# A change to a kernel

A Trainium2 kernel in raw Bass. Each change is traced through the code before it is run; then its result is given, and at the end why.

## The reference

~~~python
import numpy as np
import jax
import jax.numpy as jnp
def _softmax(x, axis=-1):
    return jax.nn.softmax(x, axis=axis)
def _gelu(x):
    return jax.nn.gelu(x, approximate=True)
def _silu(x):
    return jax.nn.silu(x)
def _sigmoid(x):
    return jax.nn.sigmoid(x)
def _layernorm(x, axis=-1, eps=1e-05):
    m = jnp.mean(x, axis=axis, keepdims=True)
    v = jnp.var(x, axis=axis, keepdims=True)
    return (x - m) / jnp.sqrt(v + eps)
def _scatter_add(tgt, idx, src, axis=0):
    return tgt.at[idx].add(src)
def _segment_sum(src, seg, n):
    return jax.ops.segment_sum(src, seg, n)
kernel_name = 'mk_adaln_d1_jaxref_r8_fbd7e8'
def setup_inputs(seed: int=0):
    np.random.seed(seed)
    _w = jnp.asarray
    def _L0_attn_setup():
        import jax, jax.numpy as jnp
        import numpy as np
        HIDDEN = 128
        HEADS = 16
        HEAD_DIM = HIDDEN // HEADS
        SPARSITY_RATIO = 0.5
        key = jax.random.key(seed)
        ks = jax.random.split(key, 6)
        B, S = (2, 256)
        lim = float(np.sqrt(6.0 / (HIDDEN + HIDDEN)))
        x = jax.random.normal(ks[0], (B, S, HIDDEN), dtype=jnp.float32)
        Wq = jax.random.uniform(ks[1], (HIDDEN, HIDDEN), minval=-lim, maxval=lim, dtype=jnp.float32)
        Wk = jax.random.uniform(ks[2], (HIDDEN, HIDDEN), minval=-lim, maxval=lim, dtype=jnp.float32)
        Wv = jax.random.uniform(ks[3], (HIDDEN, HIDDEN), minval=-lim, maxval=lim, dtype=jnp.float32)
        Wo = jax.random.uniform(ks[4], (HIDDEN, HIDDEN), minval=-lim, maxval=lim, dtype=jnp.float32)
        bo = jnp.zeros((HIDDEN,), dtype=jnp.float32)
        adaptive_threshold = jnp.asarray(0.1, dtype=jnp.float32)
        return {'x': x, 'Wq': Wq, 'Wk': Wk, 'Wv': Wv, 'Wo': Wo, 'bo': bo, 'adaptive_threshold': adaptive_threshold}
    _L0_attn_in = _L0_attn_setup()
    def _L0_ffn_setup():
        import jax, jax.numpy as jnp
        import numpy as np
        B, T, C, H, E = (1, 32, 128, 256, 8)
        STD = 0.02
        key = jax.random.key(seed)
        ks = jax.random.split(key, 8)
        f32 = jnp.float32
        return {'x': jax.random.normal(ks[0], (B, T, C), f32), 'up': jax.random.normal(ks[1], (E, H, C), f32) * STD, 'gate': jax.random.normal(ks[2], (E, H, C), f32) * STD, 'down': jax.random.normal(ks[3], (E, C, H), f32) * STD, 'router': jax.random.normal(ks[4], (E, C), f32) * STD, 'w_up_s': jax.random.normal(ks[5], (H, C), f32) * STD, 'w_gate_s': jax.random.normal(ks[6], (H, C), f32) * STD, 'w_down_s': jax.random.normal(ks[7], (C, H), f32) * STD}
    _L0_ffn_in = _L0_ffn_setup()
    _L0_c = _w((lambda *s: np.random.randn(*s).astype(np.float32) * 0.05)(2, 128))
    _L0_wmod = _w((lambda *s: np.random.randn(*s).astype(np.float32) * 0.05)(128, 6 * 128) * 128 ** (-0.5))
    _d = {'L0_attn_x': _L0_attn_in['x'], 'L0_attn_Wq': _L0_attn_in['Wq'], 'L0_attn_Wk': _L0_attn_in['Wk'], 'L0_attn_Wv': _L0_attn_in['Wv'], 'L0_attn_Wo': _L0_attn_in['Wo'], 'L0_attn_bo': _L0_attn_in['bo'], 'L0_attn_adaptive_threshold': _L0_attn_in['adaptive_threshold'], 'L0_ffn_up': _L0_ffn_in['up'], 'L0_ffn_gate': _L0_ffn_in['gate'], 'L0_ffn_down': _L0_ffn_in['down'], 'L0_ffn_router': _L0_ffn_in['router'], 'L0_ffn_w_up_s': _L0_ffn_in['w_up_s'], 'L0_ffn_w_gate_s': _L0_ffn_in['w_gate_s'], 'L0_ffn_w_down_s': _L0_ffn_in['w_down_s'], 'L0_c': _L0_c, 'L0_wmod': _L0_wmod}
    _x0 = _d['L0_attn_x']
    _d['L0_attn_x'] = jax.random.normal(jax.random.fold_in(jax.random.key(seed), 1), (2, 1024, 128), dtype=_x0.dtype)
    del _x0
    return _d
def reference(L0_attn_x, L0_attn_Wq, L0_attn_Wk, L0_attn_Wv, L0_attn_Wo, L0_attn_bo, L0_attn_adaptive_threshold, L0_ffn_up, L0_ffn_gate, L0_ffn_down, L0_ffn_router, L0_ffn_w_up_s, L0_ffn_w_gate_s, L0_ffn_w_down_s, L0_c, L0_wmod):
    def _L0_attn_ref(x, Wq, Wk, Wv, Wo, bo, adaptive_threshold):
        import jax, jax.numpy as jnp
        import numpy as np
        HIDDEN = 128
        HEADS = 16
        HEAD_DIM = HIDDEN // HEADS
        SPARSITY_RATIO = 0.5
        B, S, _ = x.shape
        H, D = (HEADS, HEAD_DIM)
        q = (x @ Wq.T).reshape(B, S, H, D).transpose(0, 2, 1, 3)
        k = (x @ Wk.T).reshape(B, S, H, D).transpose(0, 2, 1, 3)
        v = (x @ Wv.T).reshape(B, S, H, D).transpose(0, 2, 1, 3)
        scores = jnp.einsum('bhqd,bhkd->bhqk', q, k) / jnp.sqrt(jnp.asarray(D, x.dtype))
        k_keep = max(1, int(S * (1.0 - SPARSITY_RATIO)))
        topv = jax.lax.top_k(scores, k_keep)[0]
        kth = topv[..., -1:]
        thr = jnp.clip(adaptive_threshold, 0.0, 1.0)
        keep = (scores >= kth) & (scores >= thr)
        neg_inf = jnp.asarray(-jnp.inf, scores.dtype)
        masked = jnp.where(keep, scores, neg_inf)
        attn = jax.nn.softmax(masked, axis=-1)
        out = jnp.einsum('bhqk,bhkd->bhqd', attn, v)
        out = out.transpose(0, 2, 1, 3).reshape(B, S, H * D)
        return out @ Wo.T + bo
    def _L0_ffn_ref(x, up, gate, down, router, w_up_s, w_gate_s, w_down_s):
        import jax, jax.numpy as jnp
        import numpy as np
        B, T, C, H, E = (1, 32, 128, 256, 8)
        STD = 0.02
        b, t, c = x.shape
        x_ = x.reshape(b * t, c)
        logits = x_ @ router.T
        idx = jnp.argmax(logits, axis=-1)
        onehot = jax.nn.one_hot(idx, router.shape[0], dtype=x.dtype)
        u = jnp.einsum('bc,ehc->ebh', x_, up)
        g = jnp.einsum('bc,ehc->ebh', x_, gate)
        h = jax.nn.silu(g) * u
        ye = jnp.einsum('ebh,ech->ebc', h, down)
        y = jnp.einsum('ebc,be->bc', ye, onehot)
        ys = jax.nn.silu(x_ @ w_gate_s.T) * (x_ @ w_up_s.T) @ w_down_s.T
        return (y + ys).reshape(b, t, c)
    x = L0_attn_x
    mod = (_silu(L0_c) @ L0_wmod).reshape(L0_c.shape[0], 6, 1, -1)
    sa, ca, ga, sb, cb, gb = (mod[:, 0], mod[:, 1], mod[:, 2], mod[:, 3], mod[:, 4], mod[:, 5])
    ga = (2 * (ga >= 0) - 1) * jnp.maximum(jnp.abs(ga), 0.25)
    gb = (2 * (gb >= 0) - 1) * jnp.maximum(jnp.abs(gb), 0.25)
    h = _layernorm(x, axis=-1) * (1 + ca) + sa
    x = x + ga * _L0_attn_ref(h, L0_attn_Wq, L0_attn_Wk, L0_attn_Wv, L0_attn_Wo, L0_attn_bo, L0_attn_adaptive_threshold)
    h = _layernorm(x, axis=-1) * (1 + cb) + sb
    x = x + gb * _L0_ffn_ref(h, L0_ffn_up, L0_ffn_gate, L0_ffn_down, L0_ffn_router, L0_ffn_w_up_s, L0_ffn_w_gate_s, L0_ffn_w_down_s)
    return x
_drawn_inputs = setup_inputs
def setup_inputs(seed=0):
    import zlib
    import numpy as np
    out = dict(_drawn_inputs(seed))
    spreads = {'L0_attn_bo': (0.0, 0.324)}
    factors = {'L0_ffn_up': 8.0,
     'L0_ffn_gate': 8.0,
     'L0_ffn_down': 8.0,
     'L0_ffn_router': 8.0,
     'L0_ffn_w_up_s': 8.0,
     'L0_ffn_w_gate_s': 8.0,
     'L0_ffn_w_down_s': 8.0}
    for name, (base, spread) in spreads.items():
        noise = np.random.default_rng([zlib.crc32(name.encode()), seed]).standard_normal(out[name].shape)
        drawn = base * np.exp(spread * noise) if base else spread * noise
        out[name] = jnp.asarray(drawn.astype(out[name].dtype))
    for name, factor in factors.items():
        out[name] = (out[name] * factor).astype(out[name].dtype)
    return out
~~~

## The kernel

This version passes the check below. Parts that the changes do not touch are left out, as marked.

~~~python
import concourse.bass as bass
from concourse import mybir
from contextlib import ExitStack
F32 = mybir.dt.float32
BF16 = mybir.dt.bfloat16
I32 = mybir.dt.int32
ACT = mybir.ActivationFunctionType
ALU = mybir.AluOpType
AX = mybir.AxisListType
P = 128
B, S, C = 2, 1024, 128
H, D = 16, 8
QT = S // P
# ... lines 14 to 17 left out
E, F = 8, 256
FB = F // P
# ... lines 20 to 26 left out
VW = 32
CHUNK = 512
CT = CHUNK // P
EPS = 1e-5
# ... lines 31 to 37 stand in the diff
BISECT = 36
def prepare(nc, T, x, wq, wk, wv, wo, bo, thr, up, gate, down, router, up_s, gate_s, down_s, c_in, wmod, qk_aug):
    sem = T.sem
    loads = sem("prep_loads"); att_loads = sem("prep_att_loads"); cload = sem("prep_c_load"); consts = sem("prep_consts")
    chain_p = sem("prep_chain_pool")
    silu_done = sem("prep_silu"); mod_ready = sem("prep_mod_ready"); mod_done = sem("prep_mod_done")
    wt_ready = sem("prep_wt_ready"); wt_done = sem("prep_wt_done")
    chain = sem("prep_chain_dve"); chain_a = sem("prep_chain_act")
    x_loaded = [sem(f"prep_x_loaded{n}") for n in range(2)]
    var_ready = sem("prep_var"); std_ready = sem("prep_std"); xhat_ready = sem("prep_xhat")
    xt_ready = sem("prep_xt"); ht_ready = sem("prep_ht")
# ... lines 49 to 54 left out
    NCH = B * S // CHUNK
    with nc.Block() as block:
        @block.sync
        def _(sp):
            for b in range(B):
                sp.dma_start(T.cT[:, b:b + 1], c_in[b, :].rearrange("(c o) -> c o", o=1)).then_inc(cload, 16)
            sp.dma_start(T.wmod[:, :], wmod).then_inc(cload, 16)
            sp.dma_start(T.borow[:, :], bo.rearrange("(a n) -> a n", a=1)).then_inc(cload, 16)
            sp.dma_start(T.thr0[:, :], thr.partition_broadcast(P)).then_inc(cload, 16)
            sp.dma_start(T.x[:, 0:CT, :], x[0:CHUNK, :].rearrange("(t p) c -> p t c", p=P)).then_inc(x_loaded[0], 16)
            for n, w in enumerate((wq, wk, wv, wo)):
                sp.dma_start(nat[:, n, :], w).then_inc(att_loads, 16)
            sp.dma_start(T.x[:, CT:, :], x[CHUNK:, :].rearrange("(t p) c -> p t c", p=P)).then_inc(x_loaded[1], 16)
            n = 4
            for w, ws in ((gate, gate_s), (up, up_s)):
                sp.dma_start(nat[:, n:n + E * FB, :], w.rearrange("e (f p) c -> p (e f) c", p=P)).then_inc(loads, 16)
                sp.dma_start(nat[:, n + E * FB:n + (E + 1) * FB, :], ws.rearrange("(f p) c -> p f c", p=P)).then_inc(loads, 16)
                n += (E + 1) * FB
            sp.dma_start(nat[:, n:n + E * FB, :].rearrange("p (e f) n -> p e (f n)", e=E), down.rearrange("e c h -> c e h")).then_inc(loads, 16)
            sp.dma_start(nat[:, n + E * FB:n + (E + 1) * FB, :].rearrange("p f n -> p (f n)"), down_s).then_inc(loads, 16)
            sp.dma_start(T.rt_nat[:, :], router).then_inc(loads, 16)
            for ch in range(NCH):
                for w in range(2):
                    sp.wait_ge(tp_done, ch * 2 + w + 1)
                    for j in range(REP):
# ... lines 80 to 82 left out
                        sp.dma_start(dst, T.qkT[:, w * PARTS + part, :]).then_inc(stored[w], 16)
# ... lines 84 to 86 left out
        def _(pool):
            n = [0]
            def link(ins):
                n[0] += 1
                ins.then_inc(chain_p, 1)
                pool.wait_ge(chain_p, n[0])
# ... lines 93 to 122 left out
            for ch in range(NCH):
                pool.wait_ge(parts_ready, (ch + 1) * CT)
                b, t0 = ch * CHUNK // S, (ch % (S // CHUNK)) * CT
# ... lines 126 to 131 left out
        def _(act):
            act.wait_ge(cload, 80)
            act.activation(T.sc[:, :], T.cT[:, :], ACT.Silu).then_inc(silu_done, 1)
            act.wait_ge(consts, 2)
            for ch in range(NCH):
                act.wait_ge(var_ready, ch + 1)
                act.activation(T.std[:, :], T.mv[:, :, 1], ACT.Sqrt, bias=T.epsc[:, 0:1]).then_inc(std_ready, 1)
                for t in range(CT):
# ... lines 140 to 145 left out
                    act.activation(T.qkp[:, t, 0, :], T.pA[:, (g % 2) * 512:(g % 2) * 512 + 2 * C], ACT.Copy).then_inc(part1, 1)
                    act.activation(T.V[:, b * H:(b + 1) * H, tt, :],
                                   T.pA[:, (g % 2) * 512 + 2 * C:(g % 2) * 512 + 3 * C].rearrange("p (h d) -> p h d", d=D),
                                   ACT.Copy).then_inc(v_done, 1)
                for w in range(2):
# ... lines 151 to 153 left out
                    act.activation(T.qkT[:, w * PARTS:(w + 1) * PARTS, :],
                                   T.pUW_b[:, w * 2048:w * 2048 + PARTS * CHUNK].rearrange("p (a n) -> p a n", a=PARTS),
                                   ACT.Copy).then_inc(tp_done, 1)
        @block.vector
        def _(dve):
            def done(ins, s, value):
                ins.then_inc(s, 1)
                dve.wait_ge(s, value)
            n = [0]
            def link(ins):
                n[0] += 1
                ins.then_inc(chain, 1)
                dve.wait_ge(chain, n[0])
            dve.wait_ge(cload, 80)
            link(dve.tensor_scalar(T.thrc[:, :], T.thr0[:, :], 0.0, 1.0, ALU.max, ALU.min))
            link(dve.tensor_scalar(T.negthr[:, :], T.thrc[:, :], -1.0, None, ALU.mult))
            dve.wait_ge(mod_ready, 1)
# ... lines 171 to 183 stand in the diff
                src = T.pO if k % 2 == 0 else T.pM
                if k == 0:
                    dve.tensor_scalar(T.wT[:, 0:C], src[:, 0:C], float(D) ** -0.5, None, ALU.mult)
                    dve.tensor_copy(T.wT[:, C:4 * C], src[:, C:4 * C]).then_inc(wt_done, 1)
                else:
                    dve.tensor_copy(T.wT[:, 4 * k * C:(4 * k + m) * C], src[:, 0:m * C]).then_inc(wt_done, 1)
            dve.wait_ge(wt_ready, groups + 1)
            dve.tensor_copy(T.rT[:, :], T.pO[:, 0:E]).then_inc(wt_done, 1)
            for ch in range(NCH):
                b = ch * CHUNK // S
                dve.wait_ge(x_loaded[min(ch, 1)], 16)
                if ch:
                    dve.wait_ge(std_ready, ch)
# ... lines 197 to 202 left out
                dve.wait_ge(std_ready, ch + 1)
# ... lines 204 to 208 left out
                if ch:
                    dve.wait_ge(xt_ready, ch)
# ... lines 211 to 213 left out
                last.then_inc(xhat_ready, 1)
                dve.wait_ge(xt_ready, ch + 1)
                if ch:
                    dve.wait_ge(qkv_ready, ch * CT)
                dve.tensor_scalar(T.hT[:, :], T.pO[:, :], T.mod[:, B + b:B + b + 1], T.mod[:, b:b + 1],
                                  ALU.mult, ALU.add).then_inc(ht_ready, 1)
                for t in range(CT):
# ... lines 221 to 224 left out
                    done(dve.tensor_tensor(T.rem[:, :], src, T.qkp[:, t, 0, :], ALU.subtract), qkv_used, g + 1)
                    link(dve.tensor_copy(T.qkp[:, t, 1, :], T.rem[:, :]))
                    done(dve.tensor_tensor(T.qkp[:, t, 2, :], T.rem[:, :], T.qkp[:, t, 1, :], ALU.subtract), parts_ready, g + 1)
        @block.tensor
        def _(pe):
            pe.wait_ge(cload, 80)
# ... lines 231 to 241 stand in the diff
            for k in range(groups):
                if k == 0:
                    pe.wait_ge(att_loads, 4 * 16)
# ... lines 245 to 248 left out
                dst = T.pO if k % 2 == 0 else T.pM
# ... lines 250 to 253 left out
            nc.tensor.transpose(T.pO[:, 0:E], T.rt_nat[:, :], T.ident[0:E, 0:E]).then_inc(wt_ready, 1)
            pe.wait_ge(wt_done, groups + 1)
            for ch in range(NCH):
                pe.wait_ge(xhat_ready, ch + 1)
                if ch:
                    pe.wait_ge(ht_ready, ch)
                for t in range(CT):
                    last = nc.tensor.transpose(T.pO[:, t * P:(t + 1) * P], T.xhat[:, t, :], T.ident[:, :])
                last.then_inc(xt_ready, 1)
                pe.wait_ge(ht_ready, ch + 1)
                for t in range(CT):
# ... lines 265 to 267 left out
                    nc.tensor.matmul(T.pA[:, (g % 2) * 512:(g % 2) * 512 + 3 * C], T.hT[:, t * P:(t + 1) * P],
                                     T.wT[:, 0:3 * C], start=True, stop=True).then_inc(qkv_ready, 1)
# ... lines 270 to 278 left out
def attention(nc, T, qk_aug):
    sem = T.sem
# ... lines 281 to 297 left out
    chain, chain_p = sem("search_chain"), sem("search_chain_pool")
# ... lines 299 to 324 left out
    with nc.Block() as block:
        @block.sync
        def _(sp):
# ... lines 328 to 335 left out
            def body(i):
                more_a = not static(i) or i < PAIRS - 1
                if b_tile(i, LAG):
                    if not (static(i) and i == 2):
                        sp.wait_ge(p_ready, (i - 2) * SLOTS)
                    load(T.QB[0:KROWS, 1, :], 0, 2 * i - 3, b_load[1])
                    load(T.KB[0:KROWS, 1, :], 1, 2 * i - 3, b_load[1])
                    aux(1)
                if more_a:
                    load_a(i, 0)
                if searches(i):
                    if b_tile(i, LAG):
                        sp.wait_ge(p_ready, (i - 2) * SLOTS + QT)
                    load(T.QB[0:KROWS, 0, :], 0, 2 * i - 2, b_load[0])
                    load(T.KB[0:KROWS, 0, :], 1, 2 * i - 2, b_load[0])
                if scores(i):
                    if searches(i):
                        sp.wait_ge(t_final, i)
                    for w, dst in ((1, T.KS), (0, T.QS)):
                        for e in range(2):
                            load(dst[0:KROWS, e, :], w, 2 * i + e, s_load)
                if searches(i):
                    sp.wait_ge(rows_copied, i)
                    aux(0)
                if more_a:
                    load_a(i, 1)
# ... lines 362 to 366 left out
        def _(pool):
# ... lines 368 to 385 left out
            def body(i):
                links = [0]
                def link(ins):
                    links[0] += 1
                    ins.then_inc(chain_p, 1)
                    pool.wait_ge(chain_p, (i - 1) * POOL_LINKS + links[0])
# ... lines 392 to 471 left out
        def _(act):
# ... lines 473 to 477 left out
            def body(i):
# ... lines 479 to 516 left out
        def _(dve):
            def done(ins, s, value):
                ins.then_inc(s, 1)
                dve.wait_ge(s, value)
# ... lines 521 to 619 left out
            def body(i):
                for n in range(SLOTS):
                    if searches(i):
                        search(i, n, 0)
                    if scores(i):
                        g = i * SLOTS + n
                        dve.wait_ge(a_ready, g + 1)
                        if not (static(i) and g < 4):
                            dve.wait_ge(a_counted, g - 3)
                        dve.tensor_scalar(T.Sc[:, n % 4, :], T.pA[:, :], 1.0, None, ALU.mult, ALU.max,
                                          accum_out=T.M[:, n:n + 1]).then_inc(a_copied, 1)
                    bt = b_tile(i, n)
                    if bt and bt[2] == 3 and not (static(i) and bt[0] < QT):
                        finish_o(head_before(i, n))
                    if searches(i):
                        search(i, n, 1)
                    if bt:
                        g, e, t = bt
                        dve.wait_ge(e_ready, g + 1)
                        dve.wait_ge(u_ready, g + 1)
                        dve.scalar_tensor_tensor(T.E[:, n % 4, :], T.pU[:, :], 0.0, T.E[:, n % 4, :],
                                                 ALU.is_ge, ALU.mult).then_inc(p_ready, 1)
                    if n == 0 and searches(i - 1):
                        take_rows(i - 1)
                    if searches(i):
                        search(i, n, 2)
# ... lines 646 to 648 left out
        def _(pe):
# ... lines 650 to 674 left out
            def search(i, n):
                if n == 1:
# ... lines 677 to 679 left out
                    F = T.Fb[:, :].rearrange("p (e t) -> p e t", e=2)
# ... lines 681 to 745 left out
            def body(i):
# ... lines 747 to 791 left out
                        search(i, n)
            iterations(pe, body)
            products(last_i, LAG)
# ... lines 795 to 826 stand in the diff
                    last = pool.tensor_copy(T.ast[:, t, :].rearrange("p (h d) -> p h d", d=D),
                                            T.attn[:, b * H:(b + 1) * H, t0 + t, :])
# ... lines 829 to 879 stand in the diff
                link(dve.tensor_tensor(T.rs[:, :], T.rs[:, :], T.std[:, :], ALU.add))
# ... lines 881 to 980 stand in the diff
            return ctx.enter_context(nc.sbuf_tensor(name, shape, dt))
        self.ident = sb("ident", [P, P], F32)
        self.ident_b = sb("ident_b", [P, P], BF16)
# ... lines 984 to 990 left out
        self.epsc = sb("epsc", [P, 1], F32)
        self.half = sb("half", [P, 2], F32)
        self.osel = sb("osel", [P, 2, D + 1], F32)
        self.thr0 = sb("thr0", [P, 1], F32)
# ... lines 995 to 1001 stand in the diff
        self.V = sb("V", [P, HEADS, QT, D], F32)
        self.Qtok = sb("Qtok", [P, HEADS, QT, PARTS, D], BF16)
        self.attn = sb("attn", [P, HEADS, QT, D], F32)
# ... lines 1005 to 1008 left out
        self.bn = sb("bn", [P, CT, 6], F32)
        self.mv = sb("mv", [P, CT, 2], F32)
        self.veps = sb("veps", [P, CT], F32)
        self.std = sb("std", [P, CT], F32)
        self.rs = sb("rs", [P, CT], F32)
        self.xhat = sb("xhat", [P, CT, C], F32)
        self.hT = sb("hT", [P, CHUNK], F32)
        self.borow = sb("borow", [1, C], F32)
        ps = ctx.enter_context(nc.psum_tensor("ps", [P, 4096], F32))
        self.pA, self.pU, self.pW = ps[:, 0:1024], ps[:, 1024:2048], ps[:, 2048:3072]
        self.pO, self.pM = ps[:, 3072:3584], ps[:, 3584:4096]
        self.pUW_b, self.pM_b = ps[:, 1024:3072].bitcast(BF16), ps[:, 3584:4096].bitcast(BF16)
        self.sem = lambda name: ctx.enter_context(nc.semaphore(name))
def place_prepare(T, nc, ctx):
    def sb(name, shape, dt):
        return ctx.enter_context(nc.sbuf_tensor(name, shape, dt))
    T.nat = sb("nat", [P, NWT, C], F32)
# ... lines 1026 to 1032 stand in the diff
    T.rt_nat = sb("rt_nat", [E, C], F32)
def place_attention(T, nc, ctx):
    def sb(name, shape, dt):
        return ctx.enter_context(nc.sbuf_tensor(name, shape, dt))
    T.QA = sb("QA", [P, 2, S], BF16)
    T.KA = sb("KA", [P, 2, S], BF16)
    T.QS = sb("QS", [P, 2, S], BF16)
    T.KS = sb("KS", [P, 2, S], BF16)
    T.E = sb("E", [P, 4, S], F32)
    T.Sc = sb("Sc", [P, 4, S], F32)
    T.Ss = sb("Ss", [P, S], F32)
    T.Wm = sb("Wm", [P, S], F32)
    T.junk_a = sb("junk_a", [P, 4, S], BF16)
    T.junk_a2 = sb("junk_a2", [P, S], BF16)
    T.M = sb("M", [P, SLOTS], F32)
    T.Mp = sb("Mp", [P, SLOTS], F32)
    T.cnt = sb("cnt", [P, SLOTS], F32)
    T.Fb = sb("Fb", [P, SLOTS], BF16)
    T.st = sb("st", [P, SLOTS, 3], BF16)
    T.posF = sb("posF", [P, SLOTS], F32)
    T.Sel = sb("Sel", [P, QT, 2, CAP], BF16)
    T.SelT = sb("SelT", [P, S], BF16)
    T.QG = sb("QG", [P, 2, QT, KROWS], BF16)
    T.gs = sb("gs", [P, 3], F32)
    T.sl = sb("sl", [P, 1], F32)
    T.dt = sb("dt", [P, 1], F32)
    T.nd = sb("nd", [P, 1], F32)
    T.ns = sb("ns", [P, 1], F32)
    T.Mq = sb("Mq", [P, SLOTS], F32)
    T.tc = sb("tc", [P, len(DAMP) + 1], F32)
    T.sg = sb("sg", [P, len(DAMP)], F32)
    T.c1 = sb("c1", [P, 1], F32)
    T.W8 = sb("W8", [P, 8], F32)
    T.h8 = sb("h8", [P, 8], F32)
    T.ix = sb("ix", [P, 1], F32)
    T.kth = sb("kth", [P, 1], F32)
    T.t3 = sb("t3", [P, PARTS], BF16)
    T.bad = sb("bad", [P, 3], F32)
    T.badb = sb("badb", [P, 1], BF16)
    T.flag = sb("flag", [P, 1], I32)
    T.Tt = sb("Tt", [P, SLOTS], F32)
    T.X = sb("X", [P, 2, SLOTS], F32)
    T.RP = sb("RP", [P, 2 * 2 * PARTS * QT], BF16)
    T.Osb = sb("Osb", [P, CHUNK], F32)
    T.rl = sb("rl", [P, QT], F32)
    T.mp0 = sb("mp0", [P, 1], F32)
    T.sk = sb("sk", [P, 1], F32)
    T.z8 = sb("z8", [P, 8], F32)
    T.cf = sb("cf", [P, 1], F32)
    T.junk_d = sb("junk_d", [P, S], BF16)
    T.lo = sb("lo", [P, 1], F32)
    T.mid = sb("mid", [P, 1], F32)
    T.stp = sb("stp", [P, 1], F32)
    T.Qc = sb("Qc", [KROWS, P], BF16)
    T.rowsT = sb("rowsT", [2 * 2 * PARTS * QT, P], BF16)
def place_feed_forward(T, nc, ctx):
    def sb(name, shape, dt):
# ... lines 1090 to 1101 stand in the diff
    T.hm = sb("hm", [P, E, FB, CHUNK], F32)
    T.ohT = sb("ohT", [E, CHUNK], BF16)
def build(nc, x, wq, wk, wv, wo, bo, thr, up, gate, down, router, up_s, gate_s, down_s, c_in, wmod, out, qk_aug):
    with ExitStack() as kept:
        T = Places(nc, kept)
# ... lines 1107 to 1132 left out
~~~

## The check

Each version is built for the chip and then run in the instruction-level simulator with its race detector on. The run must end, and the outputs must be finite and agree with the reference within bounds. A version can fail by a data race, a semaphore race, a deadlock, NaN or inf, wrong values, a read of memory that it has not written, or a refusal by the build. The simulator fills memory that was never written with NaN and refuses most reads of bytes that still belong to an earlier tile.

## Change 1, to the kernel above

~~~diff
--- before.py
+++ after.py
@@ -31,7 +31,6 @@
 NWT = 4 + 3 * (E + 1) * FB
 POOL_LINKS = 35
 LAG = 4
-FF_LINKS = 17
 DAMP = [1.0, 1.0, 0.6, 0.9, 0.5]
 SLOPE = 2.5066 / S / 4.5 / 2
 SLACK = 2.0 ** -21
@@ -171,13 +170,14 @@
             link(dve.tensor_copy(T.mod[:, :], T.pO[:, 0:6 * B]))
             for m in (1, 4):
                 link(dve.tensor_scalar(T.mod[:, m * B:(m + 1) * B], T.mod[:, m * B:(m + 1) * B], 1.0, None, ALU.add))
-            g = T.gates[:, :]
-            link(dve.tensor_copy(g, T.pM[:, 0:2 * B * C]))
-            link(dve.scalar_tensor_tensor(T.gabs[:, :], g, -1.0, g, ALU.mult, ALU.max))
-            link(dve.tensor_scalar(g, g, 0.0, 2.0, ALU.is_ge, ALU.mult))
-            link(dve.tensor_scalar(T.gabs[:, :], T.gabs[:, :], 0.25, None, ALU.max))
-            link(dve.tensor_scalar(g, g, -1.0, None, ALU.add))
-            dve.tensor_tensor(g, g, T.gabs[:, :], ALU.mult).then_inc(mod_done, 1)
+            link(dve.tensor_copy(T.gates[:, :], T.pM[:, 0:B * C]))
+            for g, size in ((T.mod[:, 5 * B:6 * B], T.gabs[:, 0:B]), (T.gates[:, :], T.gabs[:, B:B + B * C])):
+                link(dve.scalar_tensor_tensor(size, g, -1.0, g, ALU.mult, ALU.max))
+                link(dve.tensor_scalar(g, g, 0.0, 2.0, ALU.is_ge, ALU.mult))
+                link(dve.tensor_scalar(size, size, 0.25, None, ALU.max))
+                link(dve.tensor_scalar(g, g, -1.0, None, ALU.add))
+                link(dve.tensor_tensor(g, g, size, ALU.mult))
+            dve.sem_inc(mod_done, 1)
             for k in range(groups):
                 dve.wait_ge(wt_ready, k + 1)
                 m = min(4, NWT - 4 * k)
@@ -231,11 +231,9 @@
             pe.wait_ge(silu_done, 1)
             for m in range(6):
                 nc.tensor.matmul(T.pO[:, m * B:(m + 1) * B], T.wmod[:, m * C:(m + 1) * C], T.sc[:, :], start=True, stop=True)
-            for k, m in enumerate((2, 5)):
-                for b in range(B):
-                    last = nc.tensor.matmul(T.pM[:, (k * B + b) * C:(k * B + b + 1) * C],
-                                            T.sc[:, b:b + 1].broadcast_to([P, P]), T.wmod[:, m * C:(m + 1) * C],
-                                            start=True, stop=True)
+            for b in range(B):
+                last = nc.tensor.matmul(T.pM[:, b * C:(b + 1) * C], T.sc[:, b:b + 1].broadcast_to([P, P]),
+                                        T.wmod[:, 2 * C:3 * C], start=True, stop=True)
             last.then_inc(mod_ready, 1)
             pe.wait_ge(mod_done, 1)
             pe.wait_ge(consts, 2)
@@ -795,32 +793,28 @@
             gather_o(HEADS - 1)
 def feed_forward(nc, T, out):
     sem = T.sem
-    at_ready = sem("ff_attn"); att_ready = sem("ff_attnT_ready"); att_copied = sem("ff_attnT")
-    pr_ready = sem("ff_proj"); x1_ready = sem("ff_x1"); var_ready = sem("ff_var"); std_ready = sem("ff_std")
-    xhat_ready = sem("ff_xhat"); xt_ready = sem("ff_xt"); ht_ready = sem("ff_ht")
-    lg_ready = sem("ff_logits"); oh_ready = sem("ff_onehot"); ohT_ready = sem("ff_ohT"); ohT_done = sem("ff_ohT_done")
-    ohb_ready = sem("ff_ohb_ready"); mask_done = sem("ff_mask_done")
-    xe_ready = sem("ff_xe"); xe_used = sem("ff_xe_used"); gu_ready = sem("ff_gu"); silu_done = sem("ff_silu")
-    h_ready = sem("ff_h"); hm_ready = sem("ff_hm"); y_ready = sem("ff_y"); y_done = sem("ff_y_done")
-    out_done = sem("ff_out"); chain = sem("ff_chain")
+    at_ready, att_ready, att_copied = sem("ff_attn"), sem("ff_attnT_ready"), sem("ff_attnT")
+    pr_ready, x1_ready, var_ready, std_ready = sem("ff_proj"), sem("ff_x1"), sem("ff_var"), sem("ff_std")
+    xhat_ready, xt_ready, ht_ready = sem("ff_xhat"), sem("ff_xt"), sem("ff_ht")
+    lg_ready, oh_ready, ohT_ready, ohT_done = sem("ff_logits"), sem("ff_onehot"), sem("ff_ohT"), sem("ff_ohT_done")
+    ohb_ready, mask_done, xe_ready, xe_used = sem("ff_ohb_ready"), sem("ff_mask_done"), sem("ff_xe"), sem("ff_xe_used")
+    silu_done, h_ready, hm_ready = sem("ff_silu"), sem("ff_h"), sem("ff_hm")
+    sh_ready, sh_silu, sh_h = sem("ff_shared"), sem("ff_shared_silu"), sem("ff_shared_h")
+    y_ready, ys_ready, yt_ready, y_done = sem("ff_y"), sem("ff_y_scaled"), sem("ff_y_tokens"), sem("ff_y_done")
+    out_done, chain, primed = sem("ff_out"), sem("ff_chain"), sem("ff_primed")
     NCH = B * S // CHUNK
-    LN = FF_LINKS
-    def loop(eng, body):
-        body(0)
-        with eng.Fori(1, NCH) as c:
-            body(c)
+    ATT, PROJ, NORM, XT, ROUTE, ONEHOT = 1, 2, 3, 5, 6, 7
     with nc.Block() as block:
         @block.sync
         def _(sp):
-            def body(c):
+            for c in range(NCH):
                 sp.wait_ge(y_done, c + 1)
-                sp.dma_start(out[bass.ds(c * CHUNK, CHUNK), :].rearrange("(t p) c -> p t c", p=P), T.x2[:, :, :]).then_inc(out_done, 16)
-            loop(sp, body)
+                sp.dma_start(out[c * CHUNK:(c + 1) * CHUNK, :].rearrange("(t p) c -> p t c", p=P), T.x2[:, :, :]).then_inc(out_done, 16)
             sp.wait_ge(out_done, NCH * 16)
         @block.gpsimd
         def _(pool):
             for c in range(NCH):
-                b, t0 = c // 2, (c % 2) * CT
+                b, t0 = c * CT // QT, c * CT % QT
                 if c:
                     pool.wait_ge(att_ready, c)
                 for t in range(CT):
@@ -829,51 +823,74 @@
                 last.then_inc(at_ready, 1)
         @block.scalar
         def _(act):
-            for c in range(NCH):
+            def copy_att(c):
                 act.wait_ge(att_ready, c + 1)
                 if c:
                     act.wait_ge(pr_ready, c)
                 act.activation(T.attT[:, :], T.pO[:, :], ACT.Copy).then_inc(att_copied, 1)
+            def std(c):
                 act.wait_ge(var_ready, c + 1)
                 act.activation(T.std[:, :], T.mv[:, :, 1], ACT.Sqrt, bias=T.epsc[:, 0:1]).then_inc(std_ready, 1)
+                if c:
+                    act.wait_ge(primed, c)
+                act.activation(T.prime[:, 0:1], T.epsc[:, 0:1], ACT.Silu).then_inc(primed, 1)
+            def copy_onehot(c):
                 act.wait_ge(ohT_ready, c + 1)
                 if c:
                     act.wait_ge(ohb_ready, c * E)
                 act.activation(T.ohT[:, :], T.pM[0:E, :], ACT.Copy).then_inc(ohT_done, 1)
-                for e in range(E):
-                    act.wait_ge(ohb_ready, c * E + e + 1)
-                    if c and e == 0:
-                        act.wait_ge(hm_ready, c)
-                    act.activation(T.mask[:, e, :], (T.pM if e % 2 else T.pO)[:, :], ACT.Copy).then_inc(mask_done, 1)
-                for k in range(2):
-                    act.wait_ge(gu_ready, 2 * c + k + 1)
-                    if c and k == 0:
-                        act.wait_ge(h_ready, 2 * c)
-                    act.activation(T.sg2[:, k, :], T.pA[:, :], ACT.Silu).then_inc(silu_done, 1)
+            def mask(c, e):
+                act.wait_ge(ohb_ready, c * E + e + 1)
+                act.activation(T.mask[:, c % 2, e, :], T.pW[:, (e % 2) * 512:(e % 2 + 1) * 512], ACT.Copy).then_inc(mask_done, 1)
+            copy_att(0)
+            std(0)
+            copy_onehot(0)
+            mask(0, 0)
+            mask(0, 1)
+            for c in range(NCH):
+                for s in range(E):
+                    if s + 2 < E:
+                        mask(c, s + 2)
+                    if c + 1 < NCH:
+                        if s == ATT:
+                            copy_att(c + 1)
+                        if s == NORM:
+                            std(c + 1)
+                        if s == ONEHOT:
+                            copy_onehot(c + 1)
+                act.wait_ge(xe_used, (c + 1) * E)
+                act.activation(T.sg2[:, 0, :], T.pA[:, :], ACT.Silu).then_inc(silu_done, 1)
+                for f in range(FB):
+                    act.wait_ge(sh_ready, FB * c + f + 1)
+                    if c:
+                        act.wait_ge(sh_h, FB * (c - 1) + f + 1)
+                    act.activation(T.sg2[:, 1, f * 512:(f + 1) * 512], (T.pA if f else T.pW)[:, 0:512], ACT.Silu).then_inc(sh_silu, 1)
+                if c + 1 < NCH:
+                    mask(c + 1, 0)
+                    mask(c + 1, 1)
         @block.vector
         def _(dve):
+            n = [0]
             def done(ins, s, value):
                 ins.then_inc(s, 1)
                 dve.wait_ge(s, value)
-            for c in range(NCH):
-                b = c // 2
-                n = [c * LN]
-                def link(ins):
-                    n[0] += 1
-                    ins.then_inc(chain, 1)
-                    dve.wait_ge(chain, n[0])
+            def link(ins):
+                n[0] += 1
+                done(ins, chain, n[0])
+            def residual(c):
+                b, x1 = c * CT // QT, T.x1[:, c % 2, :, :]
                 dve.wait_ge(pr_ready, c + 1)
                 pr = T.pM[:, :].rearrange("p (t c) -> p t c", c=C)
-                if c:
-                    dve.wait_ge(y_done, c)
-                link(dve.tensor_tensor(T.x1[:, :, :], pr, T.gates[:, b * C:(b + 1) * C].unsqueeze(1).broadcast_to([P, CT, C]), ALU.mult))
-                done(dve.tensor_tensor(T.x1[:, :, :], T.x1[:, :, :], T.x[:, c * CT:(c + 1) * CT, :], ALU.add), x1_ready, c + 1)
-                for t in range(CT):
-                    link(dve.bn_stats(T.bn[:, t, :], T.x1[:, t, :]))
+                link(dve.tensor_tensor(x1, pr, T.gates[:, b * C:(b + 1) * C].unsqueeze(1).broadcast_to([P, CT, C]), ALU.mult))
+                done(dve.tensor_tensor(x1, x1, T.x[:, c * CT:(c + 1) * CT, :], ALU.add), x1_ready, c + 1)
+                for t in range(CT):
+                    last = dve.bn_stats(T.bn[:, t, :], T.x1[:, c % 2, t, :])
+                link(last)
                 for t in range(CT):
                     last = dve.bn_aggr(T.mv[:, t, :], T.bn[:, t, :])
                 link(last)
-                done(dve.tensor_scalar(T.veps[:, :], T.mv[:, :, 1], EPS, None, ALU.add), var_ready, c + 1)
+                dve.tensor_scalar(T.veps[:, :], T.mv[:, :, 1], EPS, None, ALU.add).then_inc(var_ready, 1)
+            def norm(c):
                 dve.wait_ge(std_ready, c + 1)
                 link(dve.reciprocal(T.rs[:, :], T.std[:, :]))
                 link(dve.tensor_tensor(T.rs[:, :], T.rs[:, :], T.veps[:, :], ALU.mult))
@@ -881,100 +898,184 @@
                 link(dve.tensor_scalar(T.rs[:, :], T.rs[:, :], 0.5, None, ALU.mult))
                 link(dve.reciprocal(T.rs[:, :], T.rs[:, :]))
                 for t in range(CT):
-                    last = dve.tensor_scalar(T.xhat[:, t, :], T.x1[:, t, :], T.mv[:, t, 0:1], T.rs[:, t:t + 1], ALU.subtract, ALU.mult)
+                    last = dve.tensor_scalar(T.xhat[:, t, :], T.x1[:, c % 2, t, :], T.mv[:, t, 0:1], T.rs[:, t:t + 1],
+                                             ALU.subtract, ALU.mult)
                 last.then_inc(xhat_ready, 1)
+            def modulate(c):
+                b = c * CT // QT
                 dve.wait_ge(xt_ready, c + 1)
-                dve.tensor_scalar(T.hT[:, :], T.pO[:, :], T.mod[:, 4 * B + b:4 * B + b + 1], T.mod[:, 3 * B + b:3 * B + b + 1],
-                                       ALU.mult, ALU.add).then_inc(ht_ready, 1)
+                dve.tensor_scalar(T.hT2[:, c % 2, :], T.pO[:, :], T.mod[:, 4 * B + b:4 * B + b + 1],
+                                  T.mod[:, 3 * B + b:3 * B + b + 1], ALU.mult, ALU.add).then_inc(ht_ready, 1)
+            def route(c):
                 dve.wait_ge(lg_ready, c + 1)
-                lg = T.pM[:, 0:CT * E].rearrange("p (t e) -> p t e", e=E)
-                link(dve.tensor_copy(T.lg[:, :, :], lg))
+                link(dve.tensor_copy(T.lg[:, :, :], T.pM[:, 0:CT * E].rearrange("p (t e) -> p t e", e=E)))
                 link(dve.tensor_reduce(T.mx[:, :], T.lg[:, :, :], AX.X, ALU.max))
                 link(dve.tensor_tensor(T.lg[:, :, :], T.lg[:, :, :], T.mx[:, :].unsqueeze(2).broadcast_to([P, CT, E]), ALU.is_ge))
                 link(dve.tensor_tensor(T.lg[:, :, :], T.lg[:, :, :], T.down_count[:, :].unsqueeze(1).broadcast_to([P, CT, E]), ALU.mult))
                 link(dve.tensor_reduce(T.mx[:, :], T.lg[:, :, :], AX.X, ALU.max))
                 dve.tensor_tensor(T.oh[:, :, :], T.lg[:, :, :], T.mx[:, :].unsqueeze(2).broadcast_to([P, CT, E]), ALU.is_equal).then_inc(oh_ready, 1)
-                for e in range(E):
-                    dve.wait_ge(mask_done, c * E + e + 1)
-                    if e >= 2:
-                        dve.wait_ge(xe_used, c * (E - 1) + e - 1)
-                    elif c:
-                        dve.wait_ge(xe_used, c * (E - 1))
-                    dve.tensor_tensor(T.xe[:, e % 2, :], T.hT[:, :], T.mask[:, e, :], ALU.mult).then_inc(xe_ready, 1)
-                for k in range(2):
-                    dve.wait_ge(silu_done, 2 * c + k + 1)
-                    done(dve.tensor_tensor(T.h[:, k, :], T.sg2[:, k, :], T.pU[:, :], ALU.mult), h_ready, 2 * c + k + 1)
-                    if k == 0:
-                        if c:
-                            dve.wait_ge(y_ready, c)
-                        for e in range(E):
-                            last = dve.tensor_tensor(T.hm[:, e, :, :], T.h[:, 0, :].rearrange("p (f n) -> p f n", f=FB),
-                                                     T.mask[:, e, :].unsqueeze(1).broadcast_to([P, FB, CHUNK]), ALU.mult)
-                        last.then_inc(hm_ready, 1)
-                dve.wait_ge(y_ready, c + 1)
-                y = T.pW[:, 0:512].rearrange("p (t c) -> p t c", c=C)
+            def expert_tokens(c, e):
+                dve.wait_ge(mask_done, c * E + e + 1)
+                if c or e >= 2:
+                    dve.wait_ge(xe_used, c * E + e - 1)
+                dve.tensor_tensor(T.xe[:, e % 2, :], T.hT2[:, c % 2, :], T.mask[:, c % 2, e, :], ALU.mult).then_inc(xe_ready, 1)
+            def shared_hidden(c, f):
+                dve.wait_ge(sh_silu, FB * c + f + 1)
+                up = T.pU[:, 0:512] if f else T.pW[:, 512:1024]
+                dve.tensor_tensor(T.h[:, 1, f * 512:(f + 1) * 512], T.sg2[:, 1, f * 512:(f + 1) * 512], up, ALU.mult).then_inc(sh_h, 1)
+            def finish(c):
+                dve.wait_ge(yt_ready, c + 1)
                 if c:
                     dve.wait_ge(out_done, 16 * c)
-                link(dve.tensor_tensor(T.x2[:, :, :], y, T.gates[:, (B + b) * C:(B + b + 1) * C].unsqueeze(1).broadcast_to([P, CT, C]), ALU.mult))
-                dve.tensor_tensor(T.x2[:, :, :], T.x2[:, :, :], T.x1[:, :, :], ALU.add).then_inc(y_done, 1)
-                assert n[0] == (c + 1) * LN, n[0]
+                dve.tensor_tensor(T.x2[:, :, :], T.pM[:, :].rearrange("p (t c) -> p t c", c=C), T.x1[:, c % 2, :, :],
+                                  ALU.add).then_inc(y_done, 1)
+            residual(0)
+            norm(0)
+            modulate(0)
+            route(0)
+            expert_tokens(0, 0)
+            expert_tokens(0, 1)
+            for c in range(NCH):
+                b = c * CT // QT
+                for s in range(E):
+                    if s + 2 < E:
+                        expert_tokens(c, s + 2)
+                    if s == 0 and c:
+                        finish(c - 1)
+                    if c + 1 < NCH:
+                        if s == PROJ:
+                            residual(c + 1)
+                        if s == NORM:
+                            norm(c + 1)
+                        if s == XT:
+                            modulate(c + 1)
+                        if s == ROUTE:
+                            route(c + 1)
+                dve.wait_ge(silu_done, c + 1)
+                if c:
+                    dve.wait_ge(y_ready, c)
+                done(dve.tensor_tensor(T.h[:, 0, :], T.sg2[:, 0, :], T.pU[:, :], ALU.mult), h_ready, c + 1)
+                for e in range(E):
+                    dve.tensor_tensor(T.hm[:, e, :, :], T.h[:, 0, :].rearrange("p (f n) -> p f n", f=FB),
+                                      T.mask[:, c % 2, e, :].unsqueeze(1).broadcast_to([P, FB, CHUNK]), ALU.mult).then_inc(hm_ready, 1)
+                    if e in (1, 3):
+                        shared_hidden(c, e // 2)
+                if c + 1 < NCH:
+                    expert_tokens(c + 1, 0)
+                    expert_tokens(c + 1, 1)
+                dve.wait_ge(y_ready, c + 1)
+                dve.tensor_scalar(T.yT[:, :], T.pO[:, :], T.mod[:, 5 * B + b:5 * B + b + 1], None, ALU.mult).then_inc(ys_ready, 1)
+            finish(NCH - 1)
         @block.tensor
         def _(pe):
             wT = T.wT[:, 4 * C:].rearrange("p (k e f n) -> p k e f n", k=3, e=E + 1, f=FB)
             woT = T.wT[:, 3 * C:4 * C]
-            for c in range(NCH):
+            def transpose_att(c):
                 pe.wait_ge(at_ready, c + 1)
+                if c > 1:
+                    pe.wait_ge(ys_ready, c - 1)
                 for t in range(CT):
                     last = nc.tensor.transpose(T.pO[:, t * P:(t + 1) * P], T.ast[:, t, :], T.ident[:, :])
                 last.then_inc(att_ready, 1)
+            def project(c):
                 pe.wait_ge(att_copied, c + 1)
+                if c > 1:
+                    pe.wait_ge(y_done, c - 1)
                 for t in range(CT):
                     nc.tensor.matmul(T.pM[:, t * C:(t + 1) * C], T.attT[:, t * P:(t + 1) * P], woT, start=True, stop=False)
                     last = nc.tensor.matmul(T.pM[:, t * C:(t + 1) * C], T.ones_f[0:1, :], T.borow[0:1, :], start=False, stop=True)
                 last.then_inc(pr_ready, 1)
+            def transpose_xhat(c):
                 pe.wait_ge(xhat_ready, c + 1)
                 for t in range(CT):
                     last = nc.tensor.transpose(T.pO[:, t * P:(t + 1) * P], T.xhat[:, t, :], T.ident[:, :])
                 last.then_inc(xt_ready, 1)
+            def logits(c):
                 pe.wait_ge(ht_ready, c + 1)
                 for t in range(CT):
-                    last = nc.tensor.matmul(T.pM[:, t * E:(t + 1) * E], T.hT[:, t * P:(t + 1) * P], T.rT[:, :], start=True, stop=True)
+                    last = nc.tensor.matmul(T.pM[:, t * E:(t + 1) * E], T.hT2[:, c % 2, t * P:(t + 1) * P], T.rT[:, :],
+                                            start=True, stop=True)
                 last.then_inc(lg_ready, 1)
+            def transpose_onehot(c):
                 pe.wait_ge(oh_ready, c + 1)
                 for t in range(CT):
                     last = nc.tensor.transpose(T.pM[0:E, t * P:(t + 1) * P], T.oh[:, t, :], T.ident[:, :])
                 last.then_inc(ohT_ready, 1)
-                pe.wait_ge(ohT_done, c + 1)
-                def spread(e):
-                    if e >= 2:
-                        pe.wait_ge(mask_done, c * E + e - 1)
-                    nc.tensor.matmul((T.pM if e % 2 else T.pO)[:, :], T.ident_b[0:E, e:e + 1].broadcast_to([E, P]), T.ohT[:, :],
-                                     start=True, stop=True).then_inc(ohb_ready, 1)
-                spread(0)
-                spread(1)
+            def spread(c, e):
+                if e < 2:
+                    pe.wait_ge(ohT_done, c + 1)
+                    if c:
+                        pe.wait_ge(sh_h, FB * (c - 1) + 1)
+                else:
+                    pe.wait_ge(mask_done, c * E + e - 1)
+                nc.tensor.matmul(T.pW[:, (e % 2) * 512:(e % 2 + 1) * 512], T.ident_b[0:E, e:e + 1].broadcast_to([E, P]), T.ohT[:, :],
+                                 start=True, stop=True).then_inc(ohb_ready, 1)
+            def transpose_y(c):
+                pe.wait_ge(ys_ready, c + 1)
+                if c + 1 < NCH:
+                    pe.wait_ge(ohT_done, c + 2)
+                for t in range(CT):
+                    last = nc.tensor.transpose(T.pM[:, t * P:(t + 1) * P], T.yT[:, t * P:(t + 1) * P], T.ident[:, :])
+                last.then_inc(yt_ready, 1)
+            transpose_att(0)
+            project(0)
+            transpose_xhat(0)
+            logits(0)
+            transpose_onehot(0)
+            spread(0, 0)
+            spread(0, 1)
+            for c in range(NCH):
                 for e in range(E):
                     if e + 2 < E:
-                        spread(e + 2)
+                        spread(c, e + 2)
                     pe.wait_ge(xe_ready, c * E + e + 1)
+                    if c and e == 0:
+                        pe.wait_ge(sh_h, FB * c)
                     for k, ps in ((0, T.pA), (1, T.pU)):
                         for f in range(FB):
                             last = nc.tensor.matmul(ps[:, f * 512:(f + 1) * 512], wT[:, k, e, f, :], T.xe[:, e % 2, :],
                                                     start=(e == 0), stop=(e == E - 1))
-                    last.then_inc(xe_used if e < E - 1 else gu_ready, 1)
-                pe.wait_ge(h_ready, 2 * c + 1)
-                for k, ps in ((0, T.pA), (1, T.pU)):
+                    last.then_inc(xe_used, 1)
+                    if e == 0 and c:
+                        transpose_y(c - 1)
+                    if c + 1 < NCH:
+                        if e == ATT:
+                            transpose_att(c + 1)
+                        if e == PROJ:
+                            project(c + 1)
+                        if e == XT:
+                            transpose_xhat(c + 1)
+                        if e == ROUTE:
+                            logits(c + 1)
+                        if e == ONEHOT:
+                            transpose_onehot(c + 1)
+                for f in range(FB):
+                    if f:
+                        pe.wait_ge(h_ready, c + 1)
+                    else:
+                        pe.wait_ge(mask_done, (c + 1) * E)
+                    for k in range(2):
+                        ps = (T.pU if k else T.pA)[:, 0:512] if f else T.pW[:, k * 512:(k + 1) * 512]
+                        last = nc.tensor.matmul(ps, wT[:, k, E, f, :], T.hT2[:, c % 2, :], start=True, stop=True)
+                    last.then_inc(sh_ready, 1)
+                for e in range(E + 1):
+                    if e < E:
+                        pe.wait_ge(hm_ready, c * E + e + 1)
+                    else:
+                        pe.wait_ge(sh_h, FB * (c + 1))
+                    if e == 0 and c + 1 < NCH:
+                        pe.wait_ge(ht_ready, c + 2)
+                    elif e == 0:
+                        pe.wait_ge(ys_ready, c)
                     for f in range(FB):
-                        last = nc.tensor.matmul(ps[:, f * 512:(f + 1) * 512], wT[:, k, E, f, :], T.hT[:, :], start=True, stop=True)
-                last.then_inc(gu_ready, 1)
-                pe.wait_ge(hm_ready, c + 1)
-                pe.wait_ge(h_ready, 2 * c + 2)
-                for t in range(CT):
-                    for e in range(E + 1):
-                        for f in range(FB):
-                            lhs = T.hm[:, e, f, t * P:(t + 1) * P] if e < E else T.h[:, 1, f * 512 + t * P:f * 512 + (t + 1) * P]
-                            last = nc.tensor.matmul(T.pW[:, t * C:(t + 1) * C], lhs, wT[:, 2, e, f, :],
-                                                    start=(e == 0 and f == 0), stop=(e == E and f == FB - 1))
+                        rhs = T.hm[:, e, f, :] if e < E else T.h[:, 1, f * 512:(f + 1) * 512]
+                        last = nc.tensor.matmul(T.pO[:, :], wT[:, 2, e, f, :], rhs, start=(e == 0 and f == 0),
+                                                stop=(e == E and f == FB - 1))
+                    if e == 3 and c + 1 < NCH:
+                        spread(c + 1, 0)
+                        spread(c + 1, 1)
                 last.then_inc(y_ready, 1)
+            transpose_y(NCH - 1)
 class Places:
     def __init__(self, nc, ctx):
         def sb(name, shape, dt):
@@ -995,7 +1096,7 @@
         self.thrc = sb("thrc", [P, 1], F32)
         self.negthr = sb("negthr", [P, 1], F32)
         self.mod = sb("mod", [P, 6 * B], F32)
-        self.gates = sb("gates", [P, 2 * B * C], F32)
+        self.gates = sb("gates", [P, B * C], F32)
         self.wT = sb("wT", [P, NWT * C], F32)
         self.rT = sb("rT", [P, E], F32)
         self.x = sb("x", [P, B * QT, C], F32)
@@ -1026,7 +1127,7 @@
     T.cT = sb("cT", [P, B], F32)
     T.sc = sb("sc", [P, B], F32)
     T.wmod = sb("wmod", [P, 6 * C], F32)
-    T.gabs = sb("gabs", [P, 2 * B * C], F32)
+    T.gabs = sb("gabs", [P, B + B * C], F32)
     T.qkp = sb("qkp", [P, CT, PARTS, 2 * C], BF16)
     T.rem = sb("rem", [P, 2 * C], F32)
     T.qkT = sb("qkT", [P, 2 * PARTS, CHUNK], BF16)
@@ -1090,12 +1191,15 @@
         return ctx.enter_context(nc.sbuf_tensor(name, shape, dt))
     T.ast = sb("ast", [P, CT, C], F32)
     T.attT = sb("attT", [P, CHUNK], F32)
-    T.x1 = sb("x1", [P, CT, C], F32)
+    T.x1 = sb("x1", [P, 2, CT, C], F32)
+    T.hT2 = sb("hT2", [P, 2, CHUNK], F32)
+    T.yT = sb("yT", [P, CHUNK], F32)
+    T.prime = sb("prime", [P, 1], F32)
     T.x2 = sb("x2", [P, CT, C], F32)
     T.lg = sb("lg", [P, CT, E], F32)
     T.mx = sb("mx", [P, CT], F32)
     T.oh = sb("oh", [P, CT, E], F32)
-    T.mask = sb("mask", [P, E, CHUNK], BF16)
+    T.mask = sb("mask", [P, 2, E, CHUNK], BF16)
     T.xe = sb("xe", [P, 2, CHUNK], F32)
     T.sg2 = sb("sg2", [P, 2, FB * CHUNK], F32)
     T.h = sb("h", [P, 2, FB * CHUNK], F32)
~~~

### Trace

1. Hunks in order.
 - `FF_LINKS` goes.
 - Prep DVE: `gates` shrinks to B*C columns. The second gate is formed in `T.mod[:, 5B:6B]`, `gabs` becomes B + B*C wide, and `mod_done` is raised by `dve.sem_inc`.
 - Prep PE: the gate matmuls write only `pM[:, 0:256]`.
 - Feed-forward: about 31 semaphores. The SP loop is unrolled; ACT, DVE and PE are software-pipelined over chunks.
 - Spread moves to `pW` (banks 4, 5). The shared expert uses `pW`, then bank 0 of `pA` and bank 2 of `pU`. Down output goes transposed into `pO` (bank 6), then via `yT` and a transpose into `pM` (bank 7).
 - Places: `x1`, `hT2` and `mask` get two slots; `yT` and `prime` are new.

2. Prep gates. `pO[:, 10:12]` holds sb..gb order m=5 for b=0,1, with channels on partitions, and is copied to `T.mod`. The loop over `(1, 4)` touches columns 2:4 and 8:10 only, so 10:12 stays raw until the gate code. Sizes: `gabs[:, 0:2]` and `gabs[:, 2:258]`, inside 258. Every operation is linked, so when `sem_inc` is reached the chain wait has already confirmed completion; a sequencer increment is therefore not early. `last` covers six `pO` and two `pM` matmuls, and the Trainium skill says matmuls complete in program order. No printed feed-forward line reads `gates` beyond column 256.

3. Does the transposed down product keep the value? Formerly hm was stationary and the weight moving. Now lhsT is `wT[:, 2, e, f, :]` ([hidden, C]) and rhs `hm[:, e, f, :]` ([hidden, 512]), giving [C, 512], one bank exactly. The scale `T.mod[:, 5*B + b]` is per channel, which is the partition. Transposing four 128-column blocks gives tokens by (t c), matching `x1`. The algebra equals x + gb * ffn.

4. PE at c=0. Prologue: att→pO, project→pM after `att_copied` 1, xhat→pO after `xhat_ready` 1, logits→pM after `ht_ready` 1, onehot→pM after `oh_ready` 1, spreads 0 and 1 after `ohT_done` 1. Each overwrite follows the consumer: DVE reads of `pM` precede xhat through the DVE chain. e=0: `spread(0,2)` needs `mask_done` 1, so bank 4 has been copied. e=1 needs 2. General count c*E+e-1 equals copies through e-2. This one closes.

5. Is there a cyclic wait in the interleave? Trip c=0.
 - DVE s=2 issues expert_tokens(0,4), then `residual(1)` waiting `pr_ready` 2. PE gives it after e=2, needing xe 3 (earlier) and `att_copied` 2, which ACT issues at s=1 after mask 3, before anything dependent on residual.
 - ACT s=3 does mask 5 before `std(1)`; DVE s=3 needs mask 6 counts first, then `std_ready` 2.
 - PE e=5 spreads 7 before its `xhat_ready` 2 wait. DVE s=5 issues xe 7 before `modulate(1)`.
 - PE e=6 needs xe 7 counts (s=4) and `ht_ready` 2 (s=5); e=7 needs xe 8 (s=5) and `oh_ready` 2 (s=6).
 - ACT s=7 gets `ohT_ready` 2, with `ohb_ready` 8.
 All advance.

6. Tail of c=0. ACT waits `xe_used` 8, reads `pA`. DVE waits `silu_done` 1, reads `pU`, raises `h_ready` 1. PE f=0 writes banks 4/5 after `mask_done` 8; f=1 writes banks 0 and 2 after `h_ready` 1, so both readers have left. DVE after hm 0,1 needs `sh_silu` 1: ACT needs `sh_ready` 1, given. After hm 3 it needs `sh_silu` 2, given by `h_ready`. PE at down e=3 spreads chunk 1 into banks 4/5 after `sh_h` 1, which implies ACT's bank-4 read and DVE's bank-5 read are over. ACT then runs mask(1,0) and (1,1), and DVE's `expert_tokens(1, 0)` wants mask 9 and `xe_used` 7. DVE reaches these before its `y_ready` wait, but PE needs hm 8, `sh_h` 2, `ht_ready` 2 and `ohT_done` 2, all already raised. No cycle.

7. Middle trip c=1. e=0: `sh_h` 2 guards `pA`/`pU`. `transpose_y(0)` waits `ys_ready` 1 and `ohT_done` 2, so ACT has left `pM`. DVE `finish(0)` follows xe(1,2), whose `xe_used` 9 PE raises just before that transpose. `transpose_att(2)` waits `ys_ready` 1 for `pO`. `project(2)` waits `y_done` 1 for `pM`. Down e=0 waits `ht_ready` 3, so `modulate(2)` has read bank 6. The group in bank 6 runs from e=0 to E; only spreads into other banks stand between, so no start clears it.

8. Is `pM` safe at the end, where no `project` waits on `y_done`? `transpose_y(3)` rewrites what `finish(2)` reads. It waits `ys_ready` 4, posted by a later DVE instruction than `finish(2)`; VectorE is strict FIFO per the Trainium skill's PSUM page. Between them DVE also passes `done(..., h_ready, 4)` and later waits, and `finish(2)` is an earlier instruction. Whether the detector takes in-order completion here rests on the same form as `last.then_inc(xhat_ready, 1)` after four separate writes, which this version relies on throughout.

9. Slots in SBUF.
 - `x1`: residual(2) overwrites slot 0 after `pr_ready` 3, which needs `y_done` 1, i.e. finish(0).
 - `hT2`: modulate(2) needs `xt_ready` 3, issued by PE after all chunk-0 matmuls.
 - `mask` slot 0 for chunk 2: ACT needs `ohb_ready` 17, behind `hm_ready` 12, so all eight chunk-0 hm products are counted.
 - `xe`: reuse needs c*E+e-1 uses; for (1,0) that is 7, the use of e=6 in slot 0.
 - `hm` and `h`: guarded by `y_ready` c. `sg2[:, 1]`: by `sh_h`. `ohT`: by `ohb_ready` c*E. `yT`: `y_ready` of c comes from PE after the previous transpose_y. `x2`: `out_done` 16c.
 Each reuse has a real wait.

10. Same-engine reads. The Trainium skill warns that DVE's drain does not cover a read-after-write. `hT2` is read after `lg_ready`, whose matmul waited `ht_ready`. `veps` is read after `std_ready`, whose ACT waited `var_ready`. bn_stats is linked only on the last of four; the three earlier writes rest on in-order completion, as bn_aggr and its unlinked siblings do. `h` is read after `done`. `prime` rewrites wait on `primed`.

11. Space: visible feed-forward tensors come to about 88 KiB and visible kept ones about 75 KiB, against about 208. Lines for a few kept tensors and the total semaphore count are left out; growth is about 13 KiB and 5 semaphores. Matmul and transpose operand shapes stay legal, and outputs fit single banks.

12. No fault was found. The riskiest access is `transpose_y` reusing `pM`; `pe.wait_ge(ohT_done, c + 2)`, `pe.wait_ge(y_done, c - 1)` and `ys_ready` order it. Residual risk lies in reliance on DVE in-order completion and in unseen lines. The forecast is that it will pass.

Verdict before the run: it passes the check (chance of passing: 85 in 100).

### Result

The version passed the check.

## Why change 1 passed

A near version gave wrong values:

~~~text
output 0 (2, 1024, 128): relative error 8.869e-01 (under 2e-2 is asked for); farthest at (1, 641, 104): 2.1806278228759766 for -9.42684268951416
~~~

From that version to this one (the hunks that bear on the fault; 3 others are left out):

~~~diff
--- before.py
+++ after.py
@@ -171,11 +171,12 @@
             for m in (1, 4):
                 link(dve.tensor_scalar(T.mod[:, m * B:(m + 1) * B], T.mod[:, m * B:(m + 1) * B], 1.0, None, ALU.add))
-            g = T.gates[:, :]
-            link(dve.tensor_copy(g, T.pM[:, 0:2 * B * C]))
-            link(dve.scalar_tensor_tensor(T.gabs[:, :], g, -1.0, g, ALU.mult, ALU.max))
-            link(dve.tensor_scalar(g, g, 0.0, 2.0, ALU.is_ge, ALU.mult))
-            link(dve.tensor_scalar(T.gabs[:, :], T.gabs[:, :], 0.25, None, ALU.max))
-            link(dve.tensor_scalar(g, g, -1.0, None, ALU.add))
-            dve.tensor_tensor(g, g, T.gabs[:, :], ALU.mult).then_inc(mod_done, 1)
+            link(dve.tensor_copy(T.gates[:, :], T.pM[:, 0:B * C]))
+            for g, size in ((T.mod[:, 5 * B:6 * B], T.gabs[:, 0:B]), (T.gates[:, :], T.gabs[:, B:B + B * C])):
+                link(dve.scalar_tensor_tensor(size, g, -1.0, g, ALU.mult, ALU.max))
+                link(dve.tensor_scalar(g, g, 0.0, 2.0, ALU.is_ge, ALU.mult))
+                link(dve.tensor_scalar(size, size, 0.25, None, ALU.max))
+                link(dve.tensor_scalar(g, g, -1.0, None, ALU.add))
+                link(dve.tensor_tensor(g, g, size, ALU.mult))
+            dve.sem_inc(mod_done, 1)
             for k in range(groups):
                 dve.wait_ge(wt_ready, k + 1)
~~~

The riskiest point for values is the second gate. The old code scaled y by the second half of `T.gates`, already signed and held at 0.25 or more in size. The new feed-forward scales by a per-channel column, `T.mod[:, 5 * B + b:5 * B + b + 1]`. The copy from `pO` leaves that column raw, and the `(1, 4)` loop does not touch it. What keeps it right is the loop over `(T.mod[:, 5 * B:6 * B], T.gabs[:, 0:B])`, which takes the size and its max with 0.25 in `T.gabs` and writes the sign and the product into `T.mod` itself.

The printed hunk differs only there; the 3 hunks left out are, by their number, likely the matching matmuls and the two sizes. It forms the clamped gate in the second half of `T.gates`, and `T.mod`'s gb column stays raw. By the input scales (0.05 for `L0_c`, 0.05 over the root of 128 for `L0_wmod`) raw gates are likely near 0.001, so the feed-forward term almost vanishes. That fits a finite output of 2.18 for -9.43 and a relative error of 0.887. The rule comes from the reference: `gb = (2 * (gb >= 0) - 1) * jnp.maximum(jnp.abs(gb), 0.25)`.

The trace in hindsight. The forecast was right. Steps 2 and 3 decided it: the gate code rewrites `T.mod` columns 10 to 11 in place, and the new scale reads them per partition.

Step 11 is false in its sums. "come to about 88 KiB": the feed-forward tensors total about 85.3 KiB. "growth is about 13 KiB": `x1`, `hT2`, `yT`, `prime` and `mask` add 16388 bytes and `gates` loses 1024, about 15.0 KiB net. "about 75 KiB": the printed kept tensors give about 71.6 KiB with `PARTS` 3 and `HEADS` 32, constants left out. The build still fitted.

Step 8 rested on a guess about in-order completion on DVE. The pass settles that for the checker only; on a chip it is not run. Step 11's space also leaned on left-out lines.

To carry over. When a change moves a per-column factor to a different tensor, check that every clamp, sign and offset of the reference is applied to the tensor now read, not only to the old one.
